# A change to a kernel

A Trainium2 kernel in raw Bass. Each change is traced through the code before it is run; then its result is given, and at the end why.

## The inputs

The reference program's inputs, by name, type and shape:

~~~text
x: float32 [32, 32, 512]
ctx_1024: float32 [32, 257, 512]
mask_1x1xSxS2_bk0: bool [1, 1, 32, 257]
L0_xattn_Wq: float32 [512, 512]
L0_xattn_bq: float32 [512]
L0_xattn_Wk: float32 [512, 512]
L0_xattn_bk: float32 [512]
L0_xattn_Wv: float32 [512, 512]
L0_xattn_bv: float32 [512]
L0_attn_u: float32 [512, 16]
L0_attn_v: float32 [512, 16]
L0_attn_decay_logit: float32 [16]
L0_attn_alpha_logit: float32 [16]
L0_attn_k_base_gate_logit: float32 []
L0_attn_k_base_kernel: float32 [4]
L0_attn_proj_w: float32 [512, 512]
L0_attn_proj_b: float32 [512]
L0_attn_norm1_w: float32 [512]
L0_attn_norm2_w: float32 [512]
L0_attn_mlp_w1: float32 [512, 2048]
L0_attn_mlp_b1: float32 [2048]
L0_attn_mlp_w2: float32 [2048, 512]
L0_attn_mlp_b2: float32 [512]
L0_ffn_Wq: float32 [512, 512]
L0_ffn_Wk: float32 [512, 512]
L0_ffn_Wv: float32 [512, 512]
L0_ffn_Wo: float32 [512, 512]
L0_ffn_g1: float32 [512]
L0_ffn_b1: float32 [512]
L0_ffn_g2: float32 [512]
L0_ffn_b2: float32 [512]
L0_ffn_Wg: float32 [512, 8]
L0_ffn_W1: float32 [8, 512, 256]
L0_ffn_W2: float32 [8, 256, 512]
L1_xattn_wq: float32 [512, 512]
L1_xattn_wk: float32 [512, 512]
L1_xattn_wv: float32 [512, 512]
L1_xattn_wo_w: float32 [512, 512]
L1_xattn_wo_b: float32 [512]
L1_attn_Wq: float32 [512, 512]
L1_attn_bq: float32 [512]
L1_attn_Wk: float32 [512, 512]
L1_attn_bk: float32 [512]
L1_attn_Wv: float32 [512, 512]
L1_attn_bv: float32 [512]
L1_attn_Wo: float32 [512, 512]
L1_attn_bo: float32 [512]
L1_attn_J_attn: float32 [16, 32, 32]
L1_attn_lambda_attn: float32 []
L1_ffn_router_w: float32 [512, 8]
L1_ffn_w1: float32 [8, 512, 512]
L1_ffn_w2: float32 [8, 512, 512]
L1_ffn_shared_gate_up: float32 [512, 1024]
L1_ffn_shared_down: float32 [512, 512]
L1_ffn_shared_gate_w: float32 [512, 1]
~~~

## The kernel

This version passes the check below. Parts that the changes do not touch are left out, as marked.

~~~python
from contextlib import ExitStack
import numpy as np
import concourse.bass as bass
from concourse import mybir
ALU = mybir.AluOpType
ACT = mybir.ActivationFunctionType
AX_X = mybir.AxisListType.X
F32 = mybir.dt.float32
F32R = mybir.dt.float32r
U8 = mybir.dt.uint8
U32 = mybir.dt.uint32
I32 = mybir.dt.int32
P = 128
D = 512
C = D // P
BATCH, SEQ = 32, 32
TOK = BATCH * SEQ
T = TOK // P
PB = P // SEQ
G = TOK // 512
TG = T // G
KEYS = 257
KT = 2
HEADS, DK = 16, 32
HG = 4
R = 16
E = 8
NW = 2
NCT, NCK = 7, 5
NC4 = 2
NVR = 2
NR = 2
NCL = (C - 1) * BATCH + P
NTMP = 4
# ... lines 35 to 40 stand in the diff
SCL = {"decay": (0, R), "alpha": (R, R), "gate": (2 * R, 1), "kern": (2 * R + 1, 4), "lam": (2 * R + 5, 1)}
NSCL = 2 * R + 6
SML = {"uv": (0, 2 * R)}
NSML = 2 * R
SPL = {"wg": (0, E), "router": (E, E + 1), "bk0": (2 * E + 1, 1)}
# ... lines 46 to 49 left out
NCON = 7 * P + E * E + PB + 1
def constants():
    con = np.zeros((P, NCON), np.float32)
# ... lines 53 to 59 left out
    con[:, 6 * P:7 * P] = np.where(k > q, -1e30, 0.0)
    e, f = np.meshgrid(np.arange(E), np.arange(E), indexing="ij")
    con[:, 7 * P:7 * P + E * E] = (f < e).astype(np.float32).reshape(1, -1)
    con[:, -1 - PB:-1] = (np.arange(P)[:, None] // SEQ) == np.arange(PB)
    con[:, -1] = np.arange(P) % SEQ
# ... lines 65 to 70 stand in the diff
    con[:, 0:P] = k < m
    con[:, P:2 * P] = 1.0
    con[:, 2 * P:2 * P + T] = P * np.arange(T)
    con[:, 2 * P + T:] = np.arange(NT)
    return con
# ... lines 76 to 91 stand in the diff
class Jobs:
    def __init__(self):
        self.ready, self.bank, self.drain, self.frees, self.last, self.hi = {}, {}, {}, {}, {}, {}
        self.at, self.count, self.owner = 0, {"act": 0, "dve": 0}, [None] * 8
    def add(self, key, drain, banks=1, unit=None, split=False, at=None):
        self.at = self.at + -self.at % banks if at is None else at
        b = self.at % 8
        before = [self.owner[x] for x in range(b, b + banks) if self.owner[x] is not None]
        need = {}
        for k in before:
            eng, n = self.drain[k]
            need[eng] = max(need.get(eng, 0), n)
        self.frees[key] = need
        for x in range(b, b + banks):
            self.owner[x] = key
        self.at = (b + banks) % 8
        self.bank[key] = b
        self.ready[key] = len(self.ready) + 1
        self.count[drain] += 1
        self.drain[key] = (drain, self.count[drain])
        if split:
            assert drain == "dve"
            self.hi[key] = len(self.hi) + 1
        if unit is not None:
            self.last[unit] = self.ready[key]
def plan():
    J = Jobs()
# ... lines 119 to 127 left out
    def features(name, eng, unit, g, split=False):
# ... lines 129 to 135 left out
    def rows(name):
# ... lines 137 to 230 left out
        if t >= 1:
            J.add(("o5", t - 1), "dve", banks=4, split=True)
    turn(lambda t: J.add(("x5", t), "dve", unit="4.o"), "t8", lambda g: features(("sg",), "act", "5.gate", g))
    rows("rrow")
    for m in range(C):
# ... lines 236 to 244 stand in the diff
            J.add(("m1", i), "act", unit=f"6.w1.{i}")
        if i + 1 < NT:
            J.add(("xt", i + 1), "dve", split=True)
        if i >= 1:
# ... lines 249 to 258 stand in the diff
            return stack.enter_context(nc.sbuf_tensor(name, shape, dt))
        def sem(name):
            return stack.enter_context(nc.semaphore(name))
        X = sb("X", [P, T, D])
        H = sb("H", [P, T, D])
        h_at = nc.sbuf_base - 4 * T * D
        pool_area = sb("pool_area", [P, 4 * 4096])
# ... lines 266 to 283 left out
        T1, B1 = (T1h, T1l), (B1h, B1l)
        W = sb("W", [P, NW, C, D])
        SCP = sb("SCP", [P, NTMP, D])
        clh = nc.alloc_sbuf_tensor_at("clh", [P, NCL], F32R, offset=nc.sbuf_base - 4 * 2 * D)
        cll = nc.alloc_sbuf_tensor_at("cll", [P, NCL], F32R, offset=nc.sbuf_base - 4 * D)
        XN = sb("XN", [P, 2, D])
        vec = sb("vec", [P, len(VEC), C])
        row = sb("row", [P, NR, D])
        scl = sb("scl", [P, NSCL])
# ... lines 293 to 298 stand in the diff
        half = sb("half", [P, R])
        bns = sb("bns", [P, 6])
        mv = sb("mv", [P, T, 2])
        ve = sb("ve", [P, T, 3])
        rs = sb("rs", [P, T, 2])
        tiny = sb("tiny", [P, 16, 64])
# ... lines 305 to 309 left out
        idx = sb("idx", [P, TOP, T], U32)
        eid = sb("eid", [1, NT], I32)
        PS = stack.enter_context(nc.psum_tensor("PS", [P, 8, 512], F32))
        def area(first, *shape):
            n = int(np.prod(shape))
            v = pool_area[:, first:first + n]
            names = " ".join("abcd"[:len(shape)])
            return v if len(shape) == 1 else v.rearrange(f"p ({names}) -> p {names}", **{k: s for k, s in zip("abcd", shape)})
        A0, A1, A2, A3 = (area(4096 * i, C, TOK) for i in range(4))
        A2t, A3t = (area(4096 * i, T, D) for i in (2, 3))
        XNf = XN[:, :, :].rearrange("p a b -> p (a b)")
# ... lines 321 to 327 stand in the diff
        dis_ = jb[:, :, :].rearrange("p a b -> p (a b)")[:, 0:NDIS]
        ident = cst[:, 0:P]
        convm = cst[:, CON["shift"][0]:CON["shift"][0] + P]
        def con_(name):
            a, n = CON[name]
            return cst[:, a:a + n]
        def d_(name):
            a, n = DIS[name]
            return dis_[:, a:a + n]
# ... lines 337 to 342 left out
            return scl[:, a:a + n]
        def bc(ap, *shape):
            return ap.to_broadcast(shape)
        ready = sem("ready")
# ... lines 347 to 353 stand in the diff
        sel_ready = sem("sel_ready")
        idx_ready = sem("idx_ready")
        eid_ready = sem("eid_ready")
# ... lines 357 to 364 stand in the diff
        w_split = sem("w_split")
        tmp_ready = sem("tmp_ready")
        high = sem("high")
        row_in = [sem(f"row_in{i}") for i in range(NR)]
# ... lines 369 to 419 left out
        tmps = {}
# ... lines 421 to 425 left out
        y_copied = lambda i: J.drain["m2", i][1]
        def banks(key, n=1):
            b = J.bank[key]
            return PS[:, b, :] if n == 1 else PS[:, b:b + n, :]
# ... lines 430 to 452 left out
        for shape in ([(C, KEYS)] * 2 + [(KT, D)] * 2 + [(C, KT * P)] * NC4 + [(C, KEYS)] * 2 + [(KT, D)] * 2):
# ... lines 454 to 469 left out
        AT = area(2 * 4096, T, P)
        HH = A3t
        def tok(t):
            return slice(t * P, (t + 1) * P)
# ... lines 474 to 492 stand in the diff
        def low_w(u):
            s = slot(u)
            return Wl[:, s, :, :] if s < NW else W6l[:, s - NW, :, :]
        block = stack.enter_context(nc.Block())
        @block.sync
# ... lines 498 to 516 stand in the diff
                sp.dma_start(row[:, i % NR, :], rows[i:i + 1, :].to_broadcast([P, D])).then_inc(row_in[i % NR], 16)
            sp.dma_start(cst[:, :], con).then_inc(cst_in, 16)
            for t in range(T):
                sp.dma_start(X[:, t, :], x[t]).then_inc(x_in[t], 16)
            sp.dma_start(vec[:, :, :], vecs).then_inc(const_in, 16)
# ... lines 522 to 524 left out
            sp.dma_start(sml[:, :, :], small).then_inc(const_in, 16)
            sp.dma_start(sc[:, 0:NSPLW], small2).then_inc(const_in, 16)
            sp.dma_start(jb[:, :, :], jbd).then_inc(const_in, 16)
            for j in range(PB):
                sp.dma_start(mk8[j * SEQ:(j + 1) * SEQ, :], mask).then_inc(const_in, 16)
            load_row(0)
            load_row(1)
            def load_ct(i):
                if i == CT_EARLY:
                    sp.wait_ge(ready, J.ready["q", G - 1, C - 1])
# ... lines 535 to 540 left out
                sp.dma_start(CT[i % NCT], ctx_t[i]).then_inc(ctx_t_in[i % NCT], 16)
            def load_ck(i):
# ... lines 543 to 548 left out
                sp.dma_start(CK[i % NCK][:, 0:KT, :], ctx[i, 0:KT * P, :].rearrange("(k p) d -> p k d", p=P)).then_inc(ctx_in[i % NCK], 16)
            def load_cl(t):
                if t >= 2:
                    sp.wait_ge(ready, J.ready["u", t - 2])
                sp.dma_start(CL[t % 2], ctx[t * PB:(t + 1) * PB, KT * P, :]).then_inc(cl_in[t % 2], 16)
# ... lines 554 to 574 left out
            sp.wait_ge(dve_drained, J.drain["t6", T - 1][1])
            sp.wait_ge(ready, J.ready["h2", 3, G - 1, C - 1])
            sp.dma_start(ctxl, ctx_last).then_inc(last_in, 16)
            sp.wait_ge(ready, J.ready["o2", 3, T - 1, 1])
            for b in range(BATCH):
                if b >= NC4:
                    sp.wait_ge(ct_split, b - NC4 + 2)
                sp.dma_start(CT4[b % NC4], ctx_t[b, :, :, 0:KT * P]).then_inc(ctx4_in[b % NC4], 16)
                if b == 1:
                    sp.wait_ge(act_drained, J.drain["vl",][1])
# ... lines 585 to 592 left out
                if NC4 <= b < NC4 + NT:
                    sp.dma_start(xs_dram[b - NC4], Z).then_inc(zeroed, 16)
            v = BATCH - 1
            sp.wait_ge(ready, J.ready["o4", v - NVR])
            sp.dma_start(vrow[0:1, v % NVR, :], VL[v:v + 1, :]).then_inc(vrow_in[v % NVR], 16)
            for u in range(28, TILE0):
# ... lines 599 to 632 stand in the diff
        def _(pe):
            def wait_banks(key):
                for eng, n in J.frees[key].items():
                    pe.wait_ge(drained[eng], n)
            def wait_unit(name):
                u = UNIT[name]
                pe.wait_ge(w_split, u + 1)
                return high_w(u), low_w(u)
# ... lines 641 to 654 left out
            def feature_major(name, w, src, g, ms=range(C)):
                for m in ms:
                    wait_banks(name + (g, m))
                    for c in range(C):
                        mm = split_product(banks(name + (g, m)), cut(w, slice(None), c, slice(m * P, (m + 1) * P)),
                                           cut(src, slice(None), c, grp(g)), c == 0, c == C - 1)
                    mm.then_inc(ready, 1)
            def token_major(key, w, src, t, chunks=range(C)):
                wait_banks(key)
                for c in chunks:
                    mm = split_product(banks(key), cut(src, slice(None), c, tok(t)), cut(w, slice(None), c, slice(None)),
                                       c == chunks[0], c == chunks[-1])
                mm.then_inc(ready, 1)
            def turn(product, name, first=None, xn=xn):
# ... lines 669 to 672 left out
                for t in range(T - LAG, T):
                    if t == T - TAIL and first is not None:
                        wait((name, TG - 1))
                        first()
                    transpose_tile(name, t, xn, XNB[name])
                wait((name, T - 1))
# ... lines 679 to 695 left out
            def wait(key):
                pe.wait_ge(*after(key))
# ... lines 698 to 903 left out
            for b in range(BATCH + 1):
# ... lines 905 to 940 left out
                if b >= 1:
                    wait(("l4", v))
                    wait(("v4", v, 1))
# ... lines 944 to 958 left out
            wait(("o4", BATCH - 1))
            turn(lambda t: token_major(("x4", t), wo4, T1, t), "t7", lambda: feature_major(("q5",), wait_unit("4.q"), T1, 0))
            feature_major(("q5",), wait_unit("4.q"), T1, 1)
# ... lines 962 to 964 left out
            wait(("k5", G - 1, C - 1))
            for g in range(G):
                for m in range(C):
                    wait_banks(("qj", g, m))
                    nc.tensor.matmul(banks(("qj", g, m)), jb[:, m, :], A2[:, m, grp(g)], start=True, stop=True).then_inc(ready, 1)
# ... lines 970 to 972 left out
            wait(("v5", T - 1))
            wait(("qj", G - 1, C - 1))
# ... lines 975 to 981 left out
            def out5(t):
                wait(("o5", t))
                token_major(("x5", t), wo5, T1, t)
            turn(out5, "t8", lambda: feature_major(("sg",), wait_unit("5.gate"), T1, 0), lambda t: H[:, t, :])
            per_token_rows("rrow", T1, "router")
# ... lines 987 to 993 stand in the diff
            at = banks(("pos",))[:, 0:T * E]
            n_of = banks(("pos",))[:, T * E:T * E + E]
            sel = tiny[:, 5, :]
            nc.tensor.matmul(at, d_("earlier"), sel, start=True, stop=False)
            for t in range(T - 1):
                nc.tensor.matmul(at[:, (t + 1) * E:].rearrange("p (t e) -> p t e", e=E), d_("ones"),
                                 bc(sel[:, t * E:(t + 1) * E].unsqueeze(1), P, T - 1 - t, E), start=False, stop=t == T - 2)
# ... lines 1001 to 1009 stand in the diff
                    mm = nc.tensor.transpose(banks(key)[:, c * P:(c + 1) * P], src[:, c * P:(c + 1) * P], ident)
                mm.then_inc(ready, 1)
            def tile_product(key, unit, pair, i):
                w = wait_unit(unit)
# ... lines 1014 to 1018 left out
            def transpose_in(i):
                pe.wait_ge(xs_in[i % NXS], 16 * (i // NXS + 1))
                transpose_rows(("xt", i), XS[:, i % NXS, :])
            transpose_in(0)
            for i in range(NT + 1):
                if i < NT:
                    wait(("xt", i))
                    tile_product(("m1", i), f"6.w1.{i}", (XTh, XTl), i)
                if i + 1 < NT:
                    transpose_in(i + 1)
                if i >= 1:
                    wait(("mt", i - 1))
                    tile_product(("m2", i - 1), f"6.w2.{i - 1}", (HTh, HTl), i - 1)
# ... lines 1032 to 1041 stand in the diff
            def step(ins):
                own[0] += 1
                ins.then_inc(act_step, 1)
# ... lines 1045 to 1051 stand in the diff
                    act.wait_ge(ready, J.last["5.up"])
                nc.scalar.copy(high_w(u), raw(u)).then_inc(w_high, 1)
            def next_after(name):
                split_high(UNIT[name] + NW)
            def drain_features(name, dst, scale=1.0, groups=range(G)):
                for g in groups:
                    for m in range(C):
                        act.wait_ge(ready, J.ready[name + (g, m)])
                        nc.scalar.activation(dst[:, m, grp(g)], banks(name + (g, m)), ACT.Copy, scale=scale).then_inc(act_drained, 1)
            def drain_rows(name, n):
                for g in range(G):
                    act.wait_ge(ready, J.ready[name, g])
                    nc.scalar.copy(XNf[0:n, grp(g)], banks((name, g))[0:n, :]).then_inc(act_drained, 1)
            def high_transposes(name, t, high_part=T1h):
                act.wait_ge(ready, J.ready[name, t])
                nc.scalar.copy(high_part[:, :, tok(t)], banks((name, t)).rearrange("p (c n) -> p c n", c=C)).then_inc(high, 1)
            def high_scaled(name, t, dst, w, b, before):
                act.wait_ge(ready, J.ready[name, t])
                free = before if t < NTMP else (name, t - NTMP)
                if free is not None:
                    act.wait_ge(dve_drained, J.drain[free][1])
                for c in range(C):
                    step(nc.scalar.activation(SCP[:, t % NTMP, c * P:(c + 1) * P], banks((name, t))[:, c * P:(c + 1) * P], ACT.Identity,
                                              scale=w[:, c:c + 1], bias=0.0 if b is None else b[:, c:c + 1]))
                act.wait_ge(act_step, own[0])
                nc.scalar.copy(dst[:, :, tok(t)], SCP[:, t % NTMP, :].rearrange("p (c n) -> p c n", c=C)).then_inc(high, 1)
            def high_of_tmp(key, i, dst):
                act.wait_ge(tmp_ready, tmps[key])
                nc.scalar.copy(dst, SCP[:, i % NTMP, :].rearrange("p (c n) -> p c n", c=C) if len(dst.shape) == 3 else SCP[:, i % NTMP, :]).then_inc(high, 1)
            def high_after_func(name, func, bias, groups=range(G)):
                keys = [name + (g, m) for g in groups for m in range(C)]
                for i in range(len(keys) + 1):
                    if i < len(keys):
# ... lines 1085 to 1087 left out
                        if n >= NTMP:
                            act.wait_ge(dve_drained, J.drain[ring[n - NTMP]][1])
# ... lines 1090 to 1092 left out
                    if i >= 1:
# ... lines 1094 to 1096 left out
                        nc.scalar.copy(B1h[:, key[-1], grp(key[-2])], SCP[:, n % NTMP, :]).then_inc(high, 1)
                    before = mine
            def high_values(name, v):
                act.wait_ge(ready, J.ready[name, v])
                src = banks((name, v), 4)[:, :, 0:P].rearrange("p j (h q) -> p j h q", h=C)
# ... lines 1102 to 1120 left out
            for t in range(T + 1):
                if t < T:
                    act.wait_ge(bias_ready, soft["s", t])
                    nc.scalar.activation(P1[:, t % 2, :], banks(("s", t))[:, 0:KEYS], ACT.Exp, bias=tiny[:, 2 + t % 2, 0:1],
                                         scale=float(D) ** -0.5, accum_out=tiny[:, 4 + t % 2, 0:1]).then_inc(act_drained, 1)
# ... lines 1126 to 1166 left out
            for t in range(T + 1):
                if t < T:
# ... lines 1169 to 1172 left out
                    nc.scalar.activation(SCP[:, t % 2, :].rearrange("p (l n) -> p l n", l=HG), bk[:, :, 0:P], ACT.Copy,
                                         scale=float(DK) ** -0.5).then_inc(act_drained, 1)
# ... lines 1175 to 1249 left out
            def drain_tanh(n, b, dst, th, g):
                for m in range(C):
                    act.wait_ge(ready, J.ready[n, g, m])
                    step(nc.scalar.activation(dst[:, m, grp(g)], banks((n, g, m)), ACT.Identity, bias=v_(b)[:, m:m + 1]))
                    nc.scalar.activation(th[:, m, grp(g)], banks((n, g, m)), ACT.Tanh, bias=v_(b)[:, m:m + 1]).then_inc(act_drained, 1)
# ... lines 1255 to 1262 left out
            act.wait_ge(zeroed, 16 * NT)
# ... lines 1264 to 1267 left out
            for g in range(G):
                for m in range(C):
                    act.wait_ge(ready, J.ready["qj", g, m])
                    nc.scalar.activation(QJ[:, m, grp(g)], banks(("qj", g, m)), ACT.Copy, scale=tiny[:, 11, 0:1]).then_inc(act_drained, 1)
            next_after("4.v")
            for t in range(T + 1):
                if t < T:
                    act.wait_ge(bias_ready, soft["s5", t])
                    nc.scalar.activation(SCP[:, t % 2, :], SCP[:, t % 2, :], ACT.Exp).then_inc(exp_ready, 1)
# ... lines 1277 to 1280 left out
            def gate_silu(g, ms=range(C)):
                for m in ms:
                    act.wait_ge(ready, J.ready["sg", g, m])
                    nc.scalar.activation(A2[:, m, grp(g)], banks(("sg", g, m)), ACT.Silu).then_inc(act_drained, 1)
            gate_silu(0)
            for t in range(T - TAIL, T):
# ... lines 1287 to 1317 stand in the diff
        @block.gpsimd
        def _(pool):
            def power(name, n=1):
                for t in range(T):
                    pool.wait_ge(base_ready, powers[name, t])
                    nc.gpsimd.tensor_tensor(rs[:, t, 0:n], ve[:, t, 0:n], half[:, 0:n], ALU.pow).then_inc(power_ready, 1)
            def add_row(name, dst, reader, first):
                i = ROW.index(name)
                pool.wait_ge(row_in[i % NR], 16 * (i // NR + 1))
                for t in range(T):
                    pool.wait_ge(reader, first + t + 1)
                    nc.gpsimd.tensor_tensor(dst[:, t, :], dst[:, t, :], r_(name), ALU.add).then_inc(bias_added, 1)
# ... lines 1330 to 1348 left out
            pool.wait_ge(zeroed, 16 * NT)
            pool.wait_ge(idx_ready, 1)
            rows_in = xs_dram.rearrange("i p d -> (i p) d")
            for t in range(T):
# ... lines 1353 to 1366 stand in the diff
            def link(ins):
                steps[0] += 1
                ins.then_inc(dve_step, 1)
                dve.wait_ge(dve_step, steps[0])
# ... lines 1371 to 1387 left out
            def norm(name, job, src, t):
# ... lines 1389 to 1391 left out
                xt = XN[:, t % 2, :]
                if name == "n8":
                    nc.vector.tensor_scalar(H[:, t, :], X[:, t, :], mv[:, t, 0:1], rs[:, t, 0:1],
                                            ALU.subtract, ALU.mult).then_inc(xn_ready, 1)
                elif name == "n3":
                    nc.vector.tensor_scalar(xt, H[:, t, :], rs[:, t, 0:1], None, ALU.mult).then_inc(xn_ready, 1)
                elif name == "n2":
                    link(nc.vector.tensor_scalar(H[:, t, :], X[:, t, :], mv[:, t, 0:1], rs[:, t, 0:1], ALU.subtract, ALU.mult))
                    nc.vector.tensor_scalar(HH[:, t, :], H[:, t, :], rs[:, t, 1:2], None, ALU.mult).then_inc(qk_scaled, 1)
                elif name == "n4":
                    link(nc.vector.tensor_scalar(H[:, t, :], X[:, t, :], mv[:, t, 0:1], rs[:, t, 0:1], ALU.subtract, ALU.mult))
                    nc.vector.tensor_scalar(xt, H[:, t, :], rs[:, t, 1:2], None, ALU.mult).then_inc(xn_ready, 1)
                else:
                    nc.vector.tensor_scalar(xt, src[:, t, :], mv[:, t, 0:1], rs[:, t, 0:1],
                                            ALU.subtract, ALU.mult).then_inc(xn_ready, 1)
            def turn(drain_product, name, job, src, drain_tile, first=None):
                for t in range(T):
# ... lines 1409 to 1411 left out
                    dve.wait_ge(dve_drained, J.drain[done][1])
# ... lines 1413 to 1423 left out
            def split_low(u):
                if u >= len(UNITS):
                    return
                dve.wait_ge(w_high, u + 1)
                nc.vector.tensor_tensor(low_w(u), raw(u), high_w(u).bitcast(F32), ALU.subtract).then_inc(w_split, 1)
            def next_after(name):
                split_low(UNIT[name] + NW)
            def low(key, pair, at, src=None, bias=None):
                dve.wait_ge(high, J.hi[key])
                hi, lo = pair[0][at], pair[1][at]
                src = banks(key) if src is None else src
                if len(hi.shape) == 3:
                    src = src.rearrange("p (c n) -> p c n", c=C)
# ... lines 1437 to 1448 left out
            def low_values(name, v):
                dve.wait_ge(high, J.hi[name, v])
                src = banks((name, v), 4)[:, :, 0:P].rearrange("p j (h q) -> p j h q", h=C)
# ... lines 1452 to 1499 left out
            link(nc.vector.tensor_scalar(dec[:, 2, :], dec[:, 1, :], con_("pos"), None, ALU.mult))
# ... lines 1501 to 1627 left out
            def route(name, cols, renorm):
# ... lines 1629 to 1632 left out
                src = banks((name,))[:, 0:T * cols].rearrange("p (t e) -> p t e", e=cols)
# ... lines 1634 to 1646 left out
                link(nc.vector.tensor_tensor(rank_in[:, 1, :, :], rank_in[:, 1, :, :], bc(con_("before").unsqueeze(1), P, T, E * E), ALU.mult))
# ... lines 1648 to 1662 left out
            def weighted(key, t, e):
                dve.wait_ge(ready, J.ready[key])
                nc.vector.scalar_tensor_tensor(X[:, t, :], banks(key), cw[:, t, e:e + 1], X[:, t, :],
                                               ALU.mult, ALU.add).then_inc(dve_drained, 1)
# ... lines 1667 to 1702 left out
            for b in range(BATCH):
# ... lines 1704 to 1706 left out
                for k in range(KT):
                    dve.wait_ge(ready, J.ready["v4", b, k])
                    nc.vector.tensor_copy(Vb[b % 2][:, k, :], banks(("v4", b, k))).then_inc(dve_drained, 1)
# ... lines 1710 to 1712 left out
                nc.vector.tensor_tensor(S, banks(("s4", b), 4)[:, :, 0:KEYS], bc(mk[:, :].unsqueeze(1), P, C, KEYS), ALU.mult).then_inc(dve_drained, 1)
                dve.wait_ge(dve_drained, J.drain["s4", b][1])
# ... lines 1715 to 1721 left out
                nc.vector.tensor_tensor(S, S, bc(tiny[:, 1, 8:8 + C].unsqueeze(2), P, C, KEYS), ALU.mult).then_inc(prob_ready, 1)
# ... lines 1723 to 1727 left out
            turn(out4_drain, "n7", "t7", X, lambda t: low_transposes("t7", t))
# ... lines 1729 to 1732 left out
            for t in range(T):
                dve.wait_ge(ready, J.ready["v5", t])
                nc.vector.tensor_tensor(A2t[:, t, :], banks(("v5", t)), bias, ALU.add).then_inc(dve_drained, 1)
            next_after("4.v")
            for t in range(T):
                dve.wait_ge(ready, J.ready["s5", t])
                bk = banks(("s5", t), 4)
                nc.vector.scalar_tensor_tensor(SCP[:, t % 2, :].rearrange("p (l n) -> p l n", l=HG), bk[:, :, 0:P], float(DK) ** -0.5,
                                               bc(con_("causal").unsqueeze(1), P, HG, P), ALU.mult, ALU.add).then_inc(dve_drained, 1)
                dve.wait_ge(dve_drained, J.drain["s5", t][1])
# ... lines 1743 to 1750 left out
            turn(out5_drain, "n8", "t8", X, lambda t: low_transposes("t8", t))
            next_after("4.o")
            route("r6", E + 1, False)
            te = lambda row: tiny[:, row, :].rearrange("p (t e) -> p t e", e=E)
# ... lines 1755 to 1761 stand in the diff
            n_of = banks(("pos",))[:, T * E:T * E + E]
            link(nc.vector.tensor_tensor(over, bc(n_of.unsqueeze(2), P, E, T), bc(d_("full").unsqueeze(1), P, E, T), ALU.is_gt))
            link(nc.vector.reduce_sum(tiles, over, AX_X))
            link(nc.vector.tensor_tensor(over, bc(tiles.unsqueeze(1), P, E, E),
                                         con_("before").rearrange("p (e f) -> p e f", f=E), ALU.mult))
            link(nc.vector.reduce_sum(first_tile, over, AX_X))
            nc.vector.scalar_tensor_tensor(place, bc(first_tile.unsqueeze(1), P, T, E), float(P), at,
                                           ALU.mult, ALU.add).then_inc(dve_drained, 1)
            dve.wait_ge(dve_drained, J.drain["pos",][1])
            link(nc.vector.scalar_tensor_tensor(place, place, 1.0, sel, ALU.add, ALU.mult))
            step(nc.vector.reduce_max(last_slot, place, AX_X))
            link(nc.vector.reduce_sum(both, place, AX_X))
            step(nc.vector.tensor_tensor(first_slot, both, last_slot, ALU.subtract))
# ... lines 1775 to 1790 stand in the diff
            for g in range(G):
                for m in range(C):
                    i = g * C + m
                    dve.wait_ge(act_drained, J.drain["sg", g, m][1])
                    dve.wait_ge(ready, J.ready["su", g, m])
                    nc.vector.tensor_tensor(SCP[:, i % NTMP, :], banks(("su", g, m)), A2[:, m, grp(g)], ALU.mult).then_inc(tmp_ready, 1)
                    if i:
# ... lines 1798 to 1808 stand in the diff
                if i >= 1:
                    split_low(TILE0 + 2 * i + 3)
# ... lines 1811 to 1824 stand in the diff
    A = {k: np.asarray(v) for k, v in inp.items()}
    def unit(w):
        return w.reshape(C, P, D).transpose(1, 0, 2)
    mats = [A["L0_xattn_Wq"].T, A["L0_xattn_Wk"], A["L0_xattn_Wv"].T, A["L0_attn_proj_w"].T]
# ... lines 1829 to 1839 left out
    units = np.ascontiguousarray(np.stack([unit(m) for m in mats]))
# ... lines 1841 to 1843 left out
    vecs = np.ascontiguousarray(np.stack(vs).reshape(len(VEC), C, P).transpose(2, 0, 1))
    rows = np.stack([A["L0_xattn_bv"], A["L0_attn_proj_b"], A["L0_attn_mlp_b2"], A["L1_xattn_wo_b"], A["L1_attn_bv"], A["L1_attn_bo"]])
# ... lines 1846 to 1850 left out
    small = np.ascontiguousarray(sm.reshape(C, P, NSML).transpose(1, 0, 2))
    jbd = np.zeros((P, C, P), np.float32)
# ... lines 1853 to 1855 left out
    ctx = A["ctx_1024"]
    arrays = {
        "x_dram": np.ascontiguousarray(A["x"].reshape(T, P, D)),
        "ctx_dram": np.ascontiguousarray(ctx),
        "ctx_t_dram": np.pad(ctx.transpose(0, 2, 1).reshape(BATCH, C, P, KEYS).transpose(0, 2, 1, 3), ((0, 0), (0, 0), (0, 0), (0, 1))),
        "ctx_last_dram": np.ascontiguousarray(ctx[:, KEYS - 1, :].reshape(BATCH, C, P).transpose(2, 1, 0)),
        "mask_dram": np.ascontiguousarray(A["mask_1x1xSxS2_bk0"].reshape(SEQ, KEYS)),
# ... lines 1863 to 1873 stand in the diff
    return r.results[0]["out_dram"].reshape(BATCH, SEQ, D)
~~~

## The check

Each version is built for the chip and then run in the instruction-level simulator with its race detector on. The run must end, and the outputs must be finite and agree with the reference within bounds. A version can fail by a data race, a semaphore race, a deadlock, NaN or inf, wrong values, a read of memory that it has not written, or a refusal by the build. The simulator fills memory that was never written with NaN and refuses most reads of bytes that still belong to an earlier tile.

## Change 1, to the kernel above

~~~diff
--- before.py
+++ after.py
@@ -35,6 +35,7 @@
 TOP = 2
 NT = (TOK * TOP + E * (P - 1)) // P
 NW6 = 4
+NRAW = 5
 NXS, NHS, NYS = 3, 2, 3
 VEC = ["bq0", "norm1", "norm2", "mb10", "mb11", "mb12", "mb13", "g1", "b1", "g2", "b2", "bq5", "bk5"]
 ROW = ["bv0", "proj_b", "mb2", "wo_b", "bv5", "bo5"]
@@ -65,6 +66,13 @@
     return con
 DIS = {"earlier": (0, P), "ones": (P, P), "full": (2 * P, T), "tile": (2 * P + T, NT)}
 NDIS = 2 * P + T + NT
+def dispatch_rows():
+    con = np.zeros((P, TOP * T + NT, 2), np.uint32)
+    for k in range(TOP):
+        for t in range(T):
+            con[:, k * T + t, 0] = k * TOK + t * P + np.arange(P)
+    con[:, TOP * T:, 0] = TOP * TOK + np.arange(P)[:, None] + P * np.arange(NT)
+    return con.reshape(P, -1)
 def dispatch_constants():
     con = np.zeros((P, NDIS), np.float32)
     k, m = np.meshgrid(np.arange(P), np.arange(P), indexing="ij")
@@ -76,16 +84,15 @@
 UNITS = (["0.wq", "0.wk", "0.wv", "1.proj"] + [f"1.w{i}.{b}" for b in range(4) for i in (1, 2)]
          + ["2.q", "2.k", "2.v", "2.o"] + [f"2.w{i}.{b}" for b in range(4) for i in (1, 2)]
          + ["3.q", "3.k", "3.v", "3.o", "4.q", "4.k", "4.v", "4.o"]
-         + ["5.gate", "5.up"])
+         + ["5.gate", "5.up", "5.down"])
 TILE0 = len(UNITS)
 def tile_order():
     order = [("w1", 0)]
     for i in range(1, NT):
         order += [("w1", i), ("w2", i - 1)]
     return order + [("w2", NT - 1)]
-UNITS += [f"6.{w}.{i}" for w, i in tile_order()] + ["5.down"]
-DOWN_ROW = TILE0
-EXPERT_ROW = TILE0 + 1
+UNITS += [f"6.{w}.{i}" for w, i in tile_order()] + ["5.down.again"]
+EXPERT_ROW = TILE0
 UNIT = {name: i for i, name in enumerate(UNITS)}
 LAG = 3
 TAIL = 2
@@ -236,9 +243,12 @@
         J.add(("sg", 1, m), "act", unit="5.gate")
         if m == 0:
             J.add(("r6",), "dve")
-    J.add(("pos",), "dve")
+        if m == 2:
+            J.add(("pos",), "dve")
     for g in range(G):
         features(("su",), "dve", "5.up", g, True)
+    for t in range(TG):
+        J.add(("os", t), "dve", unit="5.down")
     J.add(("xt", 0), "dve", split=True)
     for i in range(NT + 1):
         if i < NT:
@@ -249,10 +259,10 @@
             J.add(("m2", i - 1), "act", unit=f"6.w2.{i - 1}")
         if i < NT:
             J.add(("mt", i), "dve", split=True)
-    for t in range(T):
-        J.add(("os", t), "dve", unit="5.down")
+    for t in range(TG, T):
+        J.add(("os", t), "dve", unit="5.down.again")
     return J
-def build(nc, x, ctx, ctx_t, ctx_last, mask, units, vecs, rows, scalars, small, small2, jbd, con, dis, xs_dram, ys_dram, out):
+def build(nc, x, ctx, ctx_t, ctx_last, mask, units, vecs, rows, scalars, small, small2, jbd, con, dis, meta, xs_dram, yt_dram, meta_dram, out):
     J = plan()
     with ExitStack() as stack:
         def sb(name, shape, dt=F32):
@@ -293,6 +303,11 @@
         sml = sb("sml", [P, C, NSML])
         cst = sb("cst", [P, NCON])
         jb = sb("jb", [P, C, P])
+        rest_at = nc.sbuf_base - 4 * C * P + 4 * (NDIS + -NDIS % 8)
+        idx2 = nc.alloc_sbuf_tensor_at("idx2", [P, TOP, T], U32, offset=rest_at)
+        whose = nc.alloc_sbuf_tensor_at("whose", [P, TOP, T, 2], U32, offset=rest_at + 4 * TOP * T)
+        of_slot = nc.alloc_sbuf_tensor_at("of_slot", [P, NT, 2], U32, offset=rest_at + 4 * 3 * TOP * T)
+        assert NDIS + 8 + 3 * TOP * T + 2 * NT <= C * P
         mk8 = sb("mk8", [P, KEYS], U8)
         mk = sb("mk", [P, KEYS])
         nm = sb("nm", [P, KEYS])
@@ -321,7 +336,8 @@
         Hf = H[:, :, :].rearrange("p a b -> p (a b)")
         QJ = Hf.rearrange("p (c t) -> p c t", c=C)
         rank_in = area(3 * 4096, 2, T, E * E)
-        W6 = area(2 * 4096, NW6 - NW, C, D)
+        W6 = area(2 * 4096, 2, C, D)
+        W6s = SCP[:, :, :]
         XS = A3t[:, 0:NXS, :]
         HS = A3t[:, NXS:NXS + NHS, :]
         YS = A3t[:, NXS + NHS:NXS + NHS + NYS, :]
@@ -347,7 +363,15 @@
         act_drained = sem("act_drained")
         dve_drained = sem("dve_drained")
         drained = {"act": act_drained, "dve": dve_drained}
-        w_full = [sem(f"w_full{i}") for i in range(NW6)]
+        w_full = [sem(f"w_full{i}") for i in range(NRAW)]
+        whose_in = sem("whose_in")
+        whose_ready = sem("whose_ready")
+        meta_in = sem("meta_in")
+        meta_zeroed = sem("meta_zeroed")
+        meta_scattered = sem("meta_scattered")
+        of_slot_in = sem("of_slot_in")
+        y_in = [sem(f"y_in{i}") for i in range(T // 2)]
+        x_done = sem("x_done")
         zero_made = sem("zero_made")
         zeroed = sem("zeroed")
         dis_in = sem("dis_in")
@@ -357,8 +381,6 @@
         scattered = sem("scattered")
         xs_in = [sem(f"xs_in{i}") for i in range(NXS)]
         ys_out = [sem(f"ys_out{i}") for i in range(NYS)]
-        gathered = [sem(f"gathered{i}") for i in range(T)]
-        gather_used = sem("gather_used")
         small_high = sem("small_high")
         small_split = sem("small_split")
         w_high = sem("w_high")
@@ -474,19 +496,18 @@
         def grp(g):
             return slice(g * 512, (g + 1) * 512)
         def slot(u):
-            return u % NW if u < TILE0 else (u - TILE0) % NW6
+            return u % NW if u < TILE0 else (u - TILE0 + 1) % NW6
+        def raw_slot(u):
+            return u % NW if u < TILE0 else (u - TILE0 + 1) % NRAW
+        def earlier(u, place):
+            return max((v for v in range(u) if place(v) == place(u)), default=None)
         def fills(u):
-            if u < TILE0:
-                return u // NW + 1
-            k = u - TILE0
-            return k // NW6 + 1 + (TILE0 // NW if k % NW6 < NW else 0)
+            return sum(raw_slot(v) == raw_slot(u) for v in range(u + 1))
         def before_in_slot(u):
-            if u < TILE0 + NW:
-                return u - NW if u >= NW else None
-            return u - NW6 if u >= TILE0 + NW6 else None
+            return earlier(u, slot)
         def raw(u):
-            s = slot(u)
-            return W[:, s, :, :] if s < NW else W6[:, s - NW, :, :]
+            s = raw_slot(u)
+            return W[:, s, :, :] if s < NW else W6[:, s - NW, :, :] if s < NRAW - 1 else W6s
         def high_w(u):
             s = slot(u)
             return Wh[:, s, :, :] if s < NW else W6h[:, s - NW, :, :]
@@ -498,19 +519,19 @@
         def _(sp):
             experts = units[EXPERT_ROW:EXPERT_ROW + 2 * E].rearrange("(e w) p c d -> e w p c d", w=2)
             def load_unit(u):
-                if before_in_slot(u) is not None:
-                    sp.wait_ge(w_split, before_in_slot(u) + 1)
+                if earlier(u, raw_slot) is not None:
+                    sp.wait_ge(w_split, earlier(u, raw_slot) + 1)
                 elif u >= TILE0:
-                    sp.wait_ge(tmp_ready, tmps["su", G - 1, C - 1])
+                    sp.wait_ge(dve_drained, J.drain["su", G - 1, C - 1][1])
                 if u < TILE0:
                     src = units[u]
-                elif UNITS[u] == "5.down":
-                    src = units[DOWN_ROW]
+                elif UNITS[u] == "5.down.again":
+                    src = units[UNIT["5.down"]]
                 else:
                     _, w, i = UNITS[u].split(".")
                     e = sp.value_load(eid[0:1, int(i):int(i) + 1], min_val=0, max_val=E - 1)
                     src = experts[bass.ds(e, 1), int(w[1]) - 1].rearrange("e p c d -> (e p) c d")
-                sp.dma_start(raw(u), src).then_inc(w_full[slot(u)], 16)
+                sp.dma_start(raw(u), src).then_inc(w_full[raw_slot(u)], 16)
             def load_row(i, before=None):
                 if before is not None:
                     sp.wait_ge(bias_added, added[before, T - 1])
@@ -599,34 +620,25 @@
                 load_unit(u)
                 if u == 29:
                     load_row(5, "wo_b")
-            sp.wait_ge(ready, J.ready["qj", G - 1, C - 1])
-            sp.dma_start(dis_, dis).then_inc(dis_in, 16)
-            def load_tile(i):
-                if i < NT:
-                    if i >= NXS:
-                        sp.wait_ge(ready, J.ready["xt", i - NXS])
-                    sp.dma_start(XS[:, i % NXS, :], xs_dram[i]).then_inc(xs_in[i % NXS], 16)
-            def store_tile(i):
-                sp.wait_ge(act_drained, y_copied(i))
-                sp.dma_start(ys_dram[i], YS[:, i % NYS, :]).then_inc(ys_out[i % NYS], 16)
+                if u == TILE0 - 2:
+                    sp.wait_ge(ready, J.ready["qj", G - 1, C - 1])
+                    sp.dma_start(dis_, dis).then_inc(dis_in, 16)
+                    sp.dma_start(whose[:, :, :, :], meta[:, 0:TOP * T * 2].rearrange("p (k t n) -> p k t n", k=TOP, n=2)).then_inc(whose_in, 16)
+                    sp.dma_start(of_slot[:, :, :], meta[:, TOP * T * 2:].rearrange("p (i n) -> p i n", n=2)).then_inc(meta_in, 16)
+                    sp.wait_ge(meta_in, 16)
+                    sp.dma_start(meta_dram.rearrange("p (i n) -> p i n", n=2), of_slot[:, :, :]).then_inc(meta_zeroed, 16)
             sp.wait_ge(eid_ready, 1)
-            for k in range(NW6):
-                load_unit(TILE0 + k)
-            sp.wait_ge(scattered, 16 * TOP * T)
-            for i in range(NXS):
-                load_tile(i)
-            for k in range(NW6, 2 * NW6):
-                load_unit(TILE0 + k)
-            for i in range(NT + 1):
-                if i >= 1:
-                    load_tile(i + NXS - 1)
-                    if TILE0 + 2 * i + 7 < len(UNITS):
-                        load_unit(TILE0 + 2 * i + 7)
-                    store_tile(i - 1)
-                if TILE0 + 2 * i + 8 < len(UNITS):
-                    load_unit(TILE0 + 2 * i + 8)
-            for t in range(T):
-                sp.wait_ge(dve_drained, J.drain["os", t][1])
+            for u in range(TILE0, len(UNITS)):
+                load_unit(u)
+            for n in range(NYS):
+                sp.wait_ge(ys_out[n], 16 * len(range(n, NT, NYS)))
+            sp.wait_ge(w_split, len(UNITS))
+            for t in range(0, T, 2):
+                for k, dst in enumerate((H, A2t)):
+                    src = yt_dram[k * TOK + t * P:k * TOK + (t + 2) * P, :].rearrange("(t p) d -> p t d", p=P)
+                    sp.dma_start(dst[:, t:t + 2, :], src).then_inc(y_in[t // 2], 16)
+            for t in range(T):
+                sp.wait_ge(x_done, TOP * (t + 1))
                 sp.dma_start(out[t], X[:, t, :]).then_inc(stored, 16)
             sp.wait_ge(stored, 16 * T)
         @block.tensor
@@ -987,7 +999,7 @@
             w = wait_unit("5.gate")
             feature_major(("sg",), w, T1, 1, [0])
             per_token("r6", "rrow", E + 1)
-            feature_major(("sg",), w, T1, 1, range(1, C))
+            feature_major(("sg",), w, T1, 1, [1, 2])
             pe.wait_ge(sel_ready, 1)
             pe.wait_ge(dis_in, 16)
             wait_banks(("pos",))
@@ -1001,9 +1013,16 @@
             for t in range(T):
                 mm = nc.tensor.matmul(n_of, d_("ones"), sel[:, t * E:(t + 1) * E], start=t == 0, stop=t == T - 1)
             mm.then_inc(ready, 1)
+            feature_major(("sg",), w, T1, 1, [3])
             w = wait_unit("5.up")
             for g in range(G):
                 feature_major(("su",), w, T1, g)
+            def shared_out(unit, tokens):
+                w = wait_unit(unit)
+                for t in tokens:
+                    wait(("su", t // TG, C - 1))
+                    token_major(("os", t), w, B1, t)
+            shared_out("5.down", range(TG))
             def transpose_rows(key, src):
                 wait_banks(key)
                 for c in range(C):
@@ -1032,10 +1051,7 @@
                 if i < NT:
                     wait(("m1", i))
                     transpose_rows(("mt", i), HS[:, i % NHS, :])
-            w = wait_unit("5.down")
-            for t in range(T):
-                wait(("su", t // TG, C - 1))
-                token_major(("os", t), w, B1, t)
+            shared_out("5.down.again", range(TG, T))
         @block.scalar
         def _(act):
             own = [0]
@@ -1045,7 +1061,7 @@
             def split_high(u):
                 if u >= len(UNITS):
                     return
-                act.wait_ge(w_full[slot(u)], 16 * fills(u))
+                act.wait_ge(w_full[raw_slot(u)], 16 * fills(u))
                 if before_in_slot(u) is not None:
                     act.wait_ge(ready, J.last[UNITS[before_in_slot(u)]])
                 elif u >= TILE0:
@@ -1287,31 +1303,46 @@
                 high_transposes("t8", t)
             next_after("4.o")
             drain_rows("rrow", E + 1)
-            gate_silu(1)
+            gate_silu(1, [0])
             act.wait_ge(bias_ready, soft["r6"])
             nc.scalar.activation(tiny[:, 6, :], tiny[:, 6, :], ACT.Exp).then_inc(exp_ready, 1)
             nc.scalar.activation(tiny[:, 12, 0:T], tiny[:, 12, 0:T], ACT.Exp, scale=-1.0).then_inc(exp_ready, 1)
+            gate_silu(1, range(1, C))
+            next_after("5.gate")
             for g in range(G):
                 for m in range(C):
                     high_of_tmp(("su", g, m), g * C + m, B1h[:, m, grp(g)])
-            for k in range(NW6):
+            def load_tile(i):
+                if i < NT:
+                    nc.scalar.dma_start(XS[:, i % NXS, :], xs_dram[i]).then_inc(xs_in[i % NXS], 16)
+            act.wait_ge(scattered, 16 * TOP * T)
+            for i in range(NXS):
+                load_tile(i)
+            for k in range(2):
                 split_high(TILE0 + k)
             def high_tile(key, dst, i):
                 act.wait_ge(ready, J.ready[key])
                 nc.scalar.copy(dst[:, i % 2, :], banks(key)).then_inc(high, 1)
             high_tile(("xt", 0), XTh, 0)
+            load_tile(NXS)
+            for k in range(2, NW6):
+                split_high(TILE0 + k)
             for i in range(NT + 1):
                 if i < NT:
                     act.wait_ge(ready, J.ready["m1", i])
                     nc.scalar.activation(HS[:, i % NHS, :], banks(("m1", i)), ACT.Silu).then_inc(act_drained, 1)
                 if i + 1 < NT:
                     high_tile(("xt", i + 1), XTh, i + 1)
+                    load_tile(i + 1 + NXS)
                 if i >= 1:
                     split_high(TILE0 + 2 * i + 3)
                     act.wait_ge(ready, J.ready["m2", i - 1])
                     if i - 1 >= NYS:
                         act.wait_ge(ys_out[(i - 1) % NYS], 16 * ((i - 1) // NYS))
-                    nc.scalar.copy(YS[:, (i - 1) % NYS, :], banks(("m2", i - 1))).then_inc(act_drained, 1)
+                    elif i == 1:
+                        act.wait_ge(of_slot_in, 16)
+                    nc.scalar.activation(YS[:, (i - 1) % NYS, :], banks(("m2", i - 1)), ACT.Copy,
+                                         scale=of_slot[:, i - 1, 1:2].bitcast(F32)).then_inc(act_drained, 1)
                 if i < NT:
                     high_tile(("mt", i), HTh, i)
                     split_high(TILE0 + 2 * i + 4)
@@ -1353,14 +1384,20 @@
                 for k in range(TOP):
                     nc.gpsimd.indirect_dma_start(rows_in, bass.IndirectOffsetOnAxis(idx[:, k, t:t + 1], 0),
                                                  H[:, t, :], None).then_inc(scattered, 16)
-            rows_out = ys_dram.rearrange("i p d -> (i p) d")
-            for n in range(NYS):
-                pool.wait_ge(ys_out[n], 16 * len(range(n, NT, NYS)))
-            for n in range(TOP * T):
-                if n >= T:
-                    pool.wait_ge(gather_used, n - T + 1)
-                nc.gpsimd.indirect_dma_start(H[:, n % T, :], None, rows_out,
-                                             bass.IndirectOffsetOnAxis(idx[:, n % TOP, n // TOP:n // TOP + 1], 0)).then_inc(gathered[n % T], 16)
+            slots = meta_dram.rearrange("p (i n) -> (p i) n", n=2)
+            pool.wait_ge(meta_zeroed, 16)
+            pool.wait_ge(whose_ready, 1)
+            for t in range(T):
+                for k in range(TOP):
+                    nc.gpsimd.indirect_dma_start(slots, bass.IndirectOffsetOnAxis(idx2[:, k, t:t + 1], 0),
+                                                 whose[:, k, t, :], None).then_inc(meta_scattered, 16)
+            pool.wait_ge(meta_scattered, 16 * TOP * T)
+            nc.gpsimd.dma_start(of_slot[:, :, :], meta_dram.rearrange("p (i n) -> p i n", n=2)).then_inc(of_slot_in, 16)
+            pool.wait_ge(of_slot_in, 16)
+            for i in range(NT):
+                pool.wait_ge(act_drained, y_copied(i))
+                nc.gpsimd.indirect_dma_start(yt_dram, bass.IndirectOffsetOnAxis(of_slot[:, i, 0:1], 0),
+                                             YS[:, i % NYS, :], None).then_inc(ys_out[i % NYS], 16)
         @block.vector
         def _(dve):
             steps = [0]
@@ -1755,7 +1792,7 @@
             sel, place, over, one = te(5), te(2), te(3), te(7)
             tiles, first_tile, end_tile = (tiny[:, 4, i * E:(i + 1) * E] for i in range(3))
             last_slot, both, first_slot = (tiny[:, 8, i * T:(i + 1) * T] for i in range(3))
-            slot_w = [tiny[:, 9, k * T:(k + 1) * T] for k in range(TOP)]
+            part_of, cell = tiny[:, 9, 0:TOP * T], tiny[:, 10, 0:TOP * T]
             dve.wait_ge(dis_in, 16)
             dve.wait_ge(ready, J.ready["pos",])
             at = banks(("pos",))[:, 0:T * E].rearrange("p (t e) -> p t e", e=E)
@@ -1775,16 +1812,27 @@
             step(nc.vector.tensor_scalar(idx[:, 1, :], last_slot, 1.0, None, ALU.subtract))
             fence()
             nc.vector.tensor_scalar(idx[:, 0, :], first_slot, 1.0, None, ALU.subtract).then_inc(idx_ready, 1)
+            dve.wait_ge(idx_ready, 1)
             link(nc.vector.tensor_tensor(end_tile, tiles, first_tile, ALU.add))
             past = rank_in[0:1, 1, :, :].rearrange("p t n -> p (t n)")[:, 0:NT * E].rearrange("p (i e) -> p i e", e=E)
             link(nc.vector.tensor_tensor(past, bc(d_("tile")[0:1].unsqueeze(2), 1, NT, E), bc(end_tile[0:1].unsqueeze(1), 1, NT, E), ALU.is_ge))
             e_of = rank_in[0:1, 0, 0, 0:NT]
             link(nc.vector.reduce_sum(e_of, past, AX_X))
             nc.vector.tensor_scalar(eid[:, :], e_of, float(E - 1), None, ALU.min).then_inc(eid_ready, 1)
+            dve.wait_ge(whose_in, 16)
             for k, at_ in enumerate((first_slot, last_slot)):
                 link(nc.vector.tensor_tensor(one, place, bc(at_.unsqueeze(2), P, T, E), ALU.is_equal))
                 link(nc.vector.tensor_tensor(one, one, cw[:, :, 0:E], ALU.mult))
-                link(nc.vector.reduce_sum(slot_w[k], one, AX_X))
+                link(nc.vector.reduce_sum(whose[:, k, :, 1].bitcast(F32), one, AX_X))
+            ix = idx[:, :, :].rearrange("p k t -> p (k t)")
+            link(nc.vector.tensor_scalar(part_of, ix, 1.0 / P, None, ALU.mult))
+            reached = pool_area[:, 3 * 4096:3 * 4096 + TOP * T * NT].rearrange("p (s i) -> p s i", i=NT)
+            link(nc.vector.tensor_tensor(reached, bc(part_of.unsqueeze(2), P, TOP * T, NT),
+                                         bc(d_("tile").unsqueeze(1), P, TOP * T, NT), ALU.is_ge))
+            link(nc.vector.reduce_sum(cell, reached, AX_X))
+            link(nc.vector.tensor_scalar(cell, cell, 1.0, float(1 - NT * P), ALU.subtract, ALU.mult))
+            nc.vector.scalar_tensor_tensor(idx2[:, :, :].rearrange("p k t -> p (k t)"), ix, float(NT), cell,
+                                           ALU.mult, ALU.add).then_inc(whose_ready, 1)
             dve.wait_ge(exp_ready, exps["sig"])
             link(nc.vector.tensor_scalar(tiny[:, 12, 0:T], tiny[:, 12, 0:T], 1.0, None, ALU.add))
             link(nc.vector.reciprocal(cw[:, :, E], tiny[:, 12, 0:T]))
@@ -1798,11 +1846,17 @@
                         gp, mp = divmod(i - 1, C)
                         low_tmp(("su", gp, mp), B1, (A_, mp, grp(gp)), i - 1)
             low_tmp(("su", G - 1, C - 1), B1, (A_, C - 1, grp(G - 1)), G * C - 1)
-            for k in range(NW6):
-                split_low(TILE0 + k)
             def low_tile(key, pair, i):
                 low(key, pair, (A_, i % 2, A_))
+            split_low(TILE0)
+            for t in range(2):
+                weighted(("os", t), t, E)
+            split_low(TILE0 + 1)
+            for t in range(2, TG):
+                weighted(("os", t), t, E)
             low_tile(("xt", 0), (XTh, XTl), 0)
+            for k in range(2, NW6):
+                split_low(TILE0 + k)
             for i in range(NT + 1):
                 if i + 1 < NT:
                     low_tile(("xt", i + 1), (XTh, XTl), i + 1)
@@ -1811,14 +1865,16 @@
                 if i < NT:
                     low_tile(("mt", i), (HTh, HTl), i)
                     split_low(TILE0 + 2 * i + 4)
-            for t in range(T):
-                for k in range(TOP):
-                    n = TOP * t + k
-                    dve.wait_ge(gathered[n % T], 16 * (n // T + 1))
-                    nc.vector.scalar_tensor_tensor(X[:, t, :], H[:, n % T, :], slot_w[k][:, t:t + 1], X[:, t, :],
-                                                   ALU.mult, ALU.add).then_inc(gather_used, 1)
-                    dve.wait_ge(gather_used, n + 1)
+            for t in range(TG, T):
                 weighted(("os", t), t, E)
+            for t in range(T):
+                dve.wait_ge(y_in[t // 2], 16 * TOP)
+                for k, src in enumerate((H, A2t)):
+                    if k:
+                        dve.wait_ge(x_done, TOP * t + k)
+                    elif t == 0:
+                        dve.wait_ge(dve_drained, J.drain["os", T - 1][1])
+                    nc.vector.tensor_tensor(X[:, t, :], X[:, t, :], src[:, t, :], ALU.add).then_inc(x_done, 1)
 def kernel(**inp):
     import concourse.bacc as _bacc
     from concourse.bass_utils import run_bass_kernel_spmd as _run
@@ -1863,11 +1919,12 @@
         "units_dram": units, "vecs_dram": vecs, "rows_dram": rows, "scalars_dram": scalars, "small_dram": small,
         "small_split_dram": np.pad(spl, ((0, 0), (0, NSPLW - C * NSPL))),
         "jbd_dram": jbd, "con_dram": constants(),
-        "dis_dram": dispatch_constants(),
+        "dis_dram": dispatch_constants(), "meta_in_dram": dispatch_rows(),
     }
     nc = _bacc.Bacc("TRN2", target_bir_lowering=False, num_devices=1)
     args = [nc.dram_tensor(k, v.shape, mybir.dt.from_np(v.dtype), kind="ExternalInput").ap() for k, v in arrays.items()]
-    args += [nc.dram_tensor(k, (NT, P, D), F32, kind="Internal").ap() for k in ("xs_dram", "ys_dram")]
+    for name, shape, dt in (("xs_dram", (NT, P, D), F32), ("yt_dram", (TOP * TOK + NT * P, D), F32), ("meta_dram", (P, NT * 2), U32)):
+        args.append(nc.dram_tensor(name, shape, dt, kind="Internal").ap())
     args.append(nc.dram_tensor("out_dram", (T, P, D), F32, kind="ExternalOutput").ap())
     build(nc, *args)
     r = _run(nc, [arrays], core_ids=[0])
~~~

### Trace

1. The hunks, in order.
- Constants: `NRAW = 5`, new `dispatch_rows()`. `"5.down"` moves before `TILE0`, `"5.down.again"` becomes the last unit.
- Plan: `("pos",)` moves after m == 2; `os` 0..3 moves before `xt` 0, the rest stays last.
- SBUF: `idx2`, `whose`, `of_slot` are laid over the tail of `jb`; `W6s` is laid over `SCP`.
- Semaphores: five `w_full`, new `whose_*`, `meta_*`, `of_slot_in`, `y_in`, `x_done`; the gather semaphores go.
- Slots: `raw_slot` is parted from `slot`.
- Sync: loads in one loop, the metadata copies, and the final reads of `yt_dram`.
- PE: `sg` split in two parts, `shared_out` called twice.
- Scalar: `next_after("5.gate")`, XS loads, a scale on the YS copy.
- GpSimd: metadata scatter, read-back, output scatter.
- Vector: `whose`, `idx2`, `os` split around the tile loop, final adds.
- Host: `meta_in_dram`, `yt_dram`, `meta_dram`.

2. Unit numbers. 4 + 8 + 4 + 8 + 8 + 3 = 35, so `TILE0` = 35: `4.v` = 30, `4.o` = 31, `5.gate` = 32, `5.up` = 33, `5.down` = 34. NT = 3064 // 128 = 23, so the 46 tile units are 35..80 and `5.down.again` = 81; `len(UNITS)` = 82.

3. The `jb` overlay. NDIS = 256 + 8 + 23 = 287, padded to 288. `idx2` takes columns 288..303, `whose` 304..335, `of_slot` 336..381, all below 512. Could a load hit `jb` while `qj` still reads it? `sp.wait_ge(ready, J.ready["qj", G - 1, C - 1])` stands before all three loads. Closed.

4. Metadata order. `of_slot` is filled under `meta_in`, sent to DRAM after that wait, and `meta_zeroed` holds back the scatters. Vector waits `whose_in` before writing column 1 of `whose`, and `whose_ready` follows linked steps. GpSimd waits `meta_scattered` 256 before the read-back into `of_slot`; the scalar engine waits `of_slot_in` 16 at i == 1, before the first scaled copy. The Trainium skill says a DMA reading what an earlier one wrote needs a wait on its completion semaphore; each pair here has one.

5. `reached` covers 16 * 23 = 368 floats at the start of the fourth area, the same bytes as `XS` slot 0. Can the scalar queue's `load_tile(0)` come before Vector finishes there? `scattered` alone does not order them, since the row scatter begins at `idx_ready`. But the scalar engine first runs all `high_of_tmp(("su", ...))`, which wait `tmp_ready` from products that Vector issues after the linked `reduce_sum(cell, ...)`. That wait orders it.

6. Raw slots. Unit 34 goes to raw slot 0, 35 to slot 1, 36 and 37 to W6, 38 to SCP, 39 to slot 0 again. Is SCP still being read when 38 lands? `sp.wait_ge(dve_drained, J.drain["su", G - 1, C - 1][1])` covers the last `su` low part, and the high copy precedes that through `high`. No conflict.

7. Splits of unit 34. Each unit needs one `split_high` (one `w_high`) and one `split_low` (one `w_split`). On the scalar engine: `next_after("4.v")` gives 32, `next_after("4.o")` gives 33, and the added `next_after("5.gate")` gives 34. Does Vector have the partner call? Its printed calls are `next_after("4.v")` (32), `next_after("4.o")` (33), then `split_low(TILE0)` = 35, `split_low(TILE0 + 1)` = 36, 37 and 38 in `range(2, NW6)`, and in the loop `TILE0 + 2 * i + 3` and `+ 4`, which run from 39 to 81 and then return at `u >= len(UNITS)`. Unit 34 is absent.

8. Could an unprinted line hold it? Between Vector's `next_after("4.o")` and `split_low(TILE0)` the unprinted parts are bodies of helpers. Hunk offsets agree (1755 to 1792, 1775 to 1812, then 1798 to 1846 after eleven added lines), so no added line is hidden there. In the old version unit 34 was `TILE0`, split by the removed `for k in range(NW6)` loop, so an unchanged line splitting it too would have counted it twice. It is missing.

9. First consequence. Units 0..33 leave `w_split` = 34. PE's `wait_unit("5.down")` waits for 35. Vector stands at `split_low(35)`, waiting for `w_high` 36. Sync loads 35 after `earlier(35, raw_slot)` = 33, which needs `w_split` 34: met. The scalar engine splits 34 and 35, giving `w_high` 36, so Vector raises `w_split` to 35 and PE goes on. It uses `low_w(34)`, slot 0, still the low part of `5.gate`: initialised bytes, small wrong values, no hang yet.

10. Middle. From here `split_low(u)` raises `w_split` to u, not u + 1. At i = 10, `m1` uses unit 35 + 19 = 54 and needs 55, which split 55 gives: 55 = 35 + 2 * 8 + 4, iteration 8. `m2` 9 uses 35 + 20 = 55 and needs 56, which split 56 gives at iteration 9 (2 * 9 + 3 = 21), before PE needs it. Load of u waits `w_split` u - 4, given by split u - 4. The lag of one delays things without closing a cycle, and every wait is stronger than intended, so no slot is overwritten early.

11. Last trip. `m2` 22 is unit 80 and needs 81. `split_low(81)` runs at i = 21, since 2 * 21 + 4 = 46, and makes 81. No further split exists: i = 22 asks for 82 and above and returns. Then PE reaches `shared_out("5.down.again", range(TG, T))` and waits `w_split` >= 82. The count ends at 81. Vector waits in `weighted(("os", 4), ...)` for a product that PE never issues, and sync waits `w_split, len(UNITS)` = 82. None of them can raise it.

12. Remaining places. `os` 0..3 are drained before `xt` 0 on Vector, as in the plan. The final reads into `H` and `A2t` come after the `ys_out` and `w_split` waits, so these would be ordered, though they are never reached.

13. Forecast. The stale low part would only show in an output, and no output is stored, because sync stops at `w_split` 82 first. No earlier race was found. The stop is certain on every schedule: 82 waited for, 81 increments made. A hang is expected.

Verdict before the run: it deadlocks (chance of passing: 3 in 100).

### Result

The version deadlocked.

~~~text
DeadlockException: Deadlock detected!
simulate(): machine quiescent with 9 timeline(s) still parked — deadlock:
  Core 0: SP is stuck at I-1244 (DMACopy, kernel.py:639): w_split (Sem135) is 81 and must be >= 82. Everything found on this core that adds to it has run; DVE I-20025 (TensorTensor, kernel.py:1465) is the last in program order.
  Core 0: PE is stuck at I-14708 (EventSemaphore, just before kernel.py:654): w_split (Sem135) is 81 and must be >= 82. Everything found on this core that adds to it has run; DVE I-20025 (TensorTensor, kernel.py:1465) is the last in program order.
  Core 0: PL is stuck at I-20083 (EventSemaphore, just after kernel.py:1399): barrier_Pool_Activation_PE_DVE_SP_gather (Sem96) is 1 and must be >= 4. SP I-20080 (Drain, just after kernel.py:642) would add 1, but comes 17 instructions after I-1244, where SP is stuck; 2 more instructions would add to it.
  Core 0: ACT is stuck at I-20075 (EventSemaphore, just after kernel.py:1344): barrier_Pool_Activation_PE_DVE_SP_release (Sem97) is 0 and must be >= 1. PL I-20084 (EventSemaphore) would add 4, but comes 1 instruction after I-20083, where PL is stuck.
  Core 0: DVE is stuck at I-20029 (TensorScalarPtr, kernel.py:1702): ready (Sem100) is 789 and must be >= 790. PE I-14720 (Matmult, kernel.py:656) would add 1
~~~

## Trying a fix

Step 7 found this fault and step 11 its stop: SP and PE need w_split 82 and have 81, while DVE's wait for ready 790 follows. Vector must split unit 34 once, after `sel_ready`; directly before `split_low(TILE0)` keeps unit order.

~~~diff
--- before.py
+++ after.py
@@ -1849,4 +1849,5 @@
             def low_tile(key, pair, i):
                 low(key, pair, (A_, i % 2, A_))
+            next_after("5.gate")
             split_low(TILE0)
             for t in range(2):
~~~

The added call makes 82 increments for 82 units, and `5.down` gets its own low part before `os` 0. Its wait for w_high 35 closes no cycle: the scalar engine makes that count before the `su` high copies, which Vector has already followed. The risk is what the stop hid: the reads of `yt_dram` into `H` and `A2t`, the last additions and the values themselves. Their printed waits appear complete, so a pass is likely. Chance of passing: 88 in 100.

The patched version passed the check.

The pass confirms that the added call supplies the missing increment and that the reads of `yt_dram`, the final additions and the values hold in the simulator; the patched version was not run on a chip. It cures the fault, since `low_w(34)` is now written too, and gives up no part of the change. By the printed code, any place between Vector's signal of `sel_ready` and `split_low(TILE0)` serves; the line that gives this signal is among those left out.

## Why change 1 failed

Each unit owes one `split_high` and one `split_low`, because `load_unit`, `wait_unit` and the final loads read `w_split` as a count of units in order. Before the change, unit 34 was `TILE0`, and the loop `for k in range(NW6)` split it on both engines. The change took that unit out of both loops and added `next_after("5.gate")` on the scalar engine alone, so Vector never split it.

A chip would be harmed too: by the code, no instruction remains that could raise the semaphore, so the run would hang (not run).

The trace in hindsight. The forecast was right. Step 7 decided it by pairing the split calls of the two engines, and step 11 carried the count to the last wait. The stop and the pass agree with step 8, which inferred from hunk offsets and the old call that no left-out line splits unit 34.

Step 10 is false in "every wait is stronger than intended"; that no slot is overwritten early is true, but it does not follow from that. That holds for the splits of units from 35 on, but PE's `wait_unit("5.down")` and `load_unit(39)` wait for `w_split` 35, meant to prove unit 34 split; in the failing version `split_low(35)` meets it. No Vector read of unit 34 exists to be overtaken, and its high copy precedes that increment, so the outcome stands.

The pass of the patched version is consistent with the orders argued in steps 5, 6 and 12.

To carry over. When a unit is moved to another place in a counted sequence, list every engine's call for each unit number and compare the total of increments with the largest value waited for; a skipped call may show only at the last wait.
